# A change to a kernel

A Trainium2 kernel in raw Bass for eight cores. Each change is traced through the code before it is run; then its result is given, and at the end why.

## The inputs

The reference program's inputs, by name, type and shape, before any split over the cores:

~~~text
x: float32 [8, 128, 256]
ctx_2048: float32 [8, 128, 256]
mask_1xSxS2_ff0: float32 [1, 128, 128]
L0_xattn_Wq: float32 [256, 2048]
L0_xattn_bq: float32 [2048]
L0_xattn_Wk: float32 [256, 512]
L0_xattn_bk: float32 [512]
L0_xattn_Wv: float32 [256, 512]
L0_xattn_bv: float32 [512]
L0_xattn_Wo: float32 [2048, 256]
L0_xattn_qn_w: float32 [128]
L0_xattn_kn_w: float32 [128]
L0_ffn_gate_weight: float32 [32, 256]
L0_ffn_gate_up_proj: float32 [32, 192, 256]
L0_ffn_down_proj: float32 [32, 256, 96]
L1_xattn_wq: float32 [256, 256]
L1_xattn_bq: float32 [256]
L1_xattn_wkv: float32 [512, 256]
L1_xattn_bkv: float32 [512]
L1_xattn_wp: float32 [256, 256]
L1_xattn_bp: float32 [256]
L1_ffn_gate_w: float32 [1024, 256]
L1_ffn_gate_b: float32 [1024]
L1_ffn_val_w: float32 [1024, 256]
L1_ffn_val_b: float32 [1024]
L1_ffn_out_w: float32 [256, 1024]
L1_ffn_out_b: float32 [256]
~~~

## The kernel

This version passes the check below. Parts that the changes do not touch are left out, as marked.

~~~python
from contextlib import ExitStack
import concourse.bass as bass
from concourse import mybir
P = 128
BANK = 512
F32 = mybir.dt.float32
F32R = mybir.dt.float32r
BF16 = mybir.dt.bfloat16
ALU = mybir.AluOpType
ACT = mybir.ActivationFunctionType
AX_X = mybir.AxisListType.X
CORES = 8
B, S, D = 8, 128, 256
KC = D // P
NH0, NKV0, HD0 = 16, 4, 128
GH = NH0 // NKV0
NE, TOPK, INTER = 32, 8, 96
THRESHOLD = 0.8
EG = 4
NG = NE // EG
GW = EG * INTER
GT = GW // P
# ... lines 23 to 28 left out
HIDDEN = 4 * D
HALF = HIDDEN // 2
QUARTER = HIDDEN // 4
QUADRANT = 32
HP = QUADRANT // HD1
HT = HIDDEN // P
RND = 12582912.0
LN_EPS, RMS_EPS = 1e-5, 1e-6
WGU = 2 * KC * GW
WDN = GT * D
WM = WGU + WDN
LEAD = 3
AHEAD = 3
# ... lines 42 to 67 stand in the diff
""".split()
def build(nc, io, out):
    with ExitStack() as ctx:
        room = ctx
        def sb(name, shape, dt=F32):
            return room.enter_context(nc.sbuf_tensor(name, shape, dt))
        psum = ctx.enter_context(nc.psum_tensor("psum", [P, 8 * BANK], F32))
        bank = [psum[:, i * BANK:(i + 1) * BANK] for i in range(8)]
        s = {n: ctx.enter_context(nc.semaphore(n)) for n in SIGNALS}
        wq_in = [ctx.enter_context(nc.semaphore(f"wq_in{g}")) for g in range(NKV0)]
        wo_in = [ctx.enter_context(nc.semaphore(f"wo_in{g}")) for g in range(NKV0)]
        wm_in = [ctx.enter_context(nc.semaphore(f"wm_in{g}")) for g in range(NG)]
# ... lines 80 to 87 left out
        wm = sb("wm", [P, NG, WM])
        wf = sb("wf", [P, 3, KC * HIDDEN])
        bias1 = sb("bias1", [P, ROWS])
        ident = sb("ident", [P, P])
        ones = sb("ones", [P, P])
        pos_half = sb("pos_half", [P, 1])
        neg_half = sb("neg_half", [P, 4])
# ... lines 95 to 98 left out
        wsum = sb("wsum", [P, 3])
# ... lines 100 to 103 left out
        mv = sb("mv", [P, 4, 2])
        vpe = sb("vpe", [P, 4])
        rstd = sb("rstd", [P, 4])
        xn = sb("xn", [P, D])
        xn_t = sb("xn_t", [P, 2, KC, S])
        x1 = sb("x1", [P, D])
# ... lines 110 to 113 left out
        wkv0 = sb("wkv0", [P, 2, KC, NKV0 * HD0])
        wq_mask = sb("wq_mask", [P, NKV0 * KC * GH * HD0 + S])
        wq = wq_mask[:, 0:NKV0 * KC * GH * HD0].rearrange("p (g c n) -> p g c n", g=NKV0, c=KC)
        mask = wq_mask[:, NKV0 * KC * GH * HD0:]
        wo = sb("wo", [P, NH0, D])
# ... lines 119 to 129 left out
        sc = sb("sc", [P, 2, GH * S])
        nmax = sb("nmax", [P, NH0])
        prob = sb("prob", [P, 2, GH * S])
        rsum = sb("rsum", [P, NH0])
        rinv = sb("rinv", [P, NH0])
        probn = sb("probn", [P, 2, GH * S])
        p_t = sb("p_t", [P, 2, GH * S])
# ... lines 137 to 142 stand in the diff
        cum_inv = sb("cum_inv", [P, 1])
        active = sb("active", [P, TOPK])
        kept = sb("kept", [P, TOPK])
        kept_sum = sb("kept_sum", [P, 1])
# ... lines 147 to 159 stand in the diff
        whole = sb("whole", [P, D])
        centred = sb("centred", [P, D + 1])
        by_127 = sb("by_127", [P, D])
# ... lines 163 to 171 stand in the diff
        x4_t = sb("x4_t", [P, KC, S], BF16)
        unit = sb("unit", [P, 3])
        inv_unit = sb("inv_unit", [P, 1])
# ... lines 175 to 201 left out
        prob1 = sb("prob1", [P, NH1, S])
        p1_t = sb("p1_t", [P, 4, HB * S])
        pv1_t = sb("pv1_t", [P, 4, S])
# ... lines 205 to 216 stand in the diff
        hid_rnd = sb("hid_rnd", [P, HIDDEN])
        hid_t = sb("hid_t", [P, HT, S], BF16)
        y = sb("y", [P, D])
        SA, SB, TURN, QA, QB, PT, OT, ACC = 0, 7, 2, 4, 5, 6, 3, 1
# ... lines 221 to 226 left out
        s1_bank = (bank[4], bank[5], bank[6], bank[7])
        H_BANK = (0, 4, 5, 3)
        turned_quarter = lambda i: by_head(bank[H_BANK[i]][:, 0:QUARTER], QUARTER // P)
# ... lines 230 to 236 stand in the diff
            if g in SPLIT_DOWN:
                engine.wait_ge(s["h_split"], SPLIT_DOWN.index(g) + 1)
            else:
# ... lines 240 to 242 left out
        def down_place(g):
            if g < PAIRED:
                return wdh[:, :], wdl[:, :]
            i, half = divmod(g - PAIRED, 2)
            at = slice(half * WDN, (half + 1) * WDN)
# ... lines 248 to 250 left out
        heads = lambda g: slice(g * GH, (g + 1) * GH)
        @block.sync
        def _(sp):
            sp.dma_start(first[:, :], io["first"]).then_inc(s["first_in"], 16)
            sp.dma_start(wkv0[:, 0], io["wk0"]).then_inc(s["wk_in"], 16)
            for g in range(NKV0 - 1):
                sp.dma_start(wq[:, g], io["wq"][g]).then_inc(wq_in[g], 16)
            sp.dma_start(wq_mask[:, (NKV0 - 1) * KC * GH * HD0:], io["wq_mask"]).then_inc(wq_in[NKV0 - 1], 16)
            sp.dma_start(wf[:, 0, :], io["gate_w"]).then_inc(s["wf_in0"], 16)
            sp.dma_start(wkv0[:, 1], io["wv0"]).then_inc(s["wv_in"], 16)
            sp.dma_start(wf[:, 1, :], io["val_w"]).then_inc(s["wf_in1"], 16)
# ... lines 262 to 268 stand in the diff
            sp.dma_start(bias1[:, :], io["bias1"].partition_broadcast(P)).then_inc(s["bias1_in"], 16)
            sp.wait_ge(s["done"], 1)
            sp.dma_start(out, y[:, :]).then_inc(s["out_stored"], 16)
            sp.wait_ge(s["out_stored"], 16)
        @block.tensor
        def _(pe):
            def turn(to, src, n, signal):
                for c in range(n):
                    last = nc.tensor.transpose(to[:, c * P:(c + 1) * P], src[:, c * P:(c + 1) * P], ident[:, :])
# ... lines 278 to 283 left out
            pe.wait_ge(s["ident"], 2)
            pe.wait_ge(s["xn1"], 1)
            turn(bank[TURN], xn, KC, "x1_turned")
            pe.wait_ge(s["bk_in"], 16)
            nc.tensor.matmul(bank[SA], ones[:, :], bk_row[:, :], start=True, stop=False)
            keep_clock(WARM_KEYS, bank[QA])
            pe.wait_ge(s["first_in"], 16)
            pe.wait_ge(s["wk_in"], 16)
# ... lines 292 to 294 left out
            def queries(g):
                if g == 0:
                    pe.wait_ge(s["x1_kept"], 1)
# ... lines 298 to 389 left out
            def weight_sizes(to, first, end):
                pe.wait_ge(s["wsum"], end)
                nc.tensor.matmul(to[:, first:end], ones[:, :], wsum[:, first:end], start=True, stop=True).then_inc(s["gamma_made"], 1)
            out_projection(1, 0, GH)
            pe.wait_ge(s["scores_read"], NKV0)
# ... lines 395 to 400 left out
            pe.wait_ge(s["p_kept"], NKV0)
            for j in range(2):
                for r in range(KC):
                    for c in range(KC):
                        last = nc.tensor.transpose(bank[(SA, PT)[j]][:, c * D + r * P:c * D + (r + 1) * P],
                                                   wqp[:, j * KC + r, c * P:(c + 1) * P], ident[:, :])
                last.then_inc(s["wqp_turned"], 1)
            pe.wait_ge(s["xn2"], 1)
# ... lines 409 to 415 stand in the diff
                last = nc.tensor.matmul(bank[TURN][:, D:D + NE], xn_t[:, 1, c, :], gate_t[:, c, :], start=c == 0, stop=c == KC - 1)
            last.then_inc(s["logits"], 1)
            def gate_up(g):
                pe.wait_ge(wm_in[g], 16)
                if g == 0:
                    pe.wait_ge(s["o_kept"], NKV0)
# ... lines 422 to 425 left out
                if g == 2:
                    pe.wait_ge(s["gamma_ready"], 1)
                if g >= 3:
                    pe.wait_ge(s["weighed"], g - 2)
                if g >= LEAD:
                    pe.wait_ge(s["x_lo"], 1)
                    for half in range(2):
                        pe.wait_ge(s["wgu_lo"], 2 * (g - LEAD) + half + 1)
                        for c in range(KC):
                            at = slice((half * KC + c) * GW, (half * KC + c + 1) * GW)
# ... lines 436 to 442 left out
                for half in range(2):
                    for c in range(KC):
                        at = (half * KC + c) * GW
# ... lines 446 to 448 left out
            def turn_hidden(g):
# ... lines 450 to 459 left out
                turn(turned_bank(g), h0[:, g % 3], GT, "h_turned")
            def down(g):
                wait_kept(pe, g)
                to = bank[ACC][:, 0:D]
                if g not in SPLIT_DOWN:
# ... lines 465 to 471 stand in the diff
                    for t in range(GT):
                        high, low = (w[:, t * D:(t + 1) * D] for w in place)
                        h_high, h_low = (h[:, g % 2, t * P:(t + 1) * P] for h in (hh, hl))
                        nc.tensor.matmul(to, h_high, high, start=False, stop=False)
                        nc.tensor.matmul(to, h_high, low, start=False, stop=False)
                        last = nc.tensor.matmul(to, h_low, high, start=False, stop=g == NG - 1 and t == GT - 1)
                last.then_inc(s["down"], 1)
            for g in range(AHEAD):
                gate_up(g)
            for g in range(NG - AHEAD):
# ... lines 482 to 484 left out
                    turn_hidden(PAIRED + 1)
                down(g)
            for g in range(NG - AHEAD, NG):
# ... lines 488 to 494 stand in the diff
                for j in range(4):
                    nc.tensor.matmul(place(j, c), q1_bias[quadrant(j), c, :], kd[quadrant(j), c, :, :], start=True, stop=False)
# ... lines 497 to 506 stand in the diff
            for j in range(KC):
                if q1_bank[j] is bank[0]:
                    pe.wait_ge(s["gamma_ready"], 2)
# ... lines 510 to 512 left out
                last.then_inc(s["q1_made"], 1)
            def scores1(c):
# ... lines 515 to 517 left out
                last.then_inc(s["s1"], 1)
            def turn_probs1(j):
                for r in range(HB):
                    if j < 3 and r == 0:
                        pe.wait_ge(s["s1_exp"], j + 1)
                    if j == 3 and r % HP == 0:
                        pe.wait_ge(s["s1_exp"], j + 1 + r // HP)
                    last = nc.tensor.transpose(p1_bank[j][:, r * S:(r + 1) * S], prob1[:, j * HB + r, :], ident[:, :])
                last.then_inc(s["p1_turned"], 1)
            def attend1(j):
                if j < 3:
                    pe.wait_ge(s["p1_kept0"], j + 1)
                else:
                    pe.wait_ge(s["p1_kept1"], 1)
# ... lines 532 to 560 left out
            pe.wait_ge(s["o_ready"], 1)
            turn(bank[TURN], whole, KC, "o_turned")
            pe.wait_ge(s["o1_kept"], 1)
            pe.wait_ge(s["wp_split"], 2)
# ... lines 565 to 568 left out
            last.then_inc(s["out1"], 1)
# ... lines 570 to 573 left out
            nc.tensor.transpose(bank[UNITS][0:3 * QUADRANT, 0:P], units[:, :], ident[:, :]).then_inc(s["x4_turned"], 1)
            pe.wait_ge(s["x4_kept"], 1)
            pe.wait_ge(s["wf_ready"], 1)
            for half in range(2):
                at = slice(half * HALF, (half + 1) * HALF)
                for c in range(KC):
                    nc.tensor.matmul(s1_bank[half], x4_t[:, c, :], w_ffn[:, 0, c * HIDDEN:][:, at], start=c == 0, stop=False)
                if half == 0:
# ... lines 582 to 588 stand in the diff
                    pe.wait_ge(s["val_b_split"], 3)
                nc.tensor.matmul(s1_bank[2 + half], units_t[:, :], val_b[:, at], start=False, stop=True).then_inc(s["mm_val"], 1)
            keep_clock(WARM_HIDDEN, bank[TURN])
            for quarter, signal, n in ((0, "h_ready0", 1), (3, "h_ready1", 1), (1, "h_ready0", 2), (2, "h_ready0", 2)):
                pe.wait_ge(s[signal], n)
# ... lines 594 to 600 stand in the diff
                                            start=i == 0 and r == 0, stop=i == 3 and r == HT // 4 - 1)
            last.then_inc(s["ffn_out"], 1)
        @block.vector
        def _(dve):
            steps = [0]
            def chained(ins):
                steps[0] += 1
                ins.then_inc(s["chain"], 1)
                dve.wait_ge(s["chain"], steps[0])
            def moments(n, src):
                i = n - 1
                chained(nc.vector.bn_stats(stats[:, i, :], src))
                chained(nc.vector.bn_aggr(mv[:, i, :], stats[:, i, :]))
            def variance(n):
                i = n - 1
                nc.vector.tensor_scalar(vpe[:, i:i + 1], mv[:, i, 1:2], LN_EPS, None, ALU.add).then_inc(s[f"vpe{n}"], 1)
            def normed(n, src):
# ... lines 618 to 636 stand in the diff
            moments(1, x[:, :])
            variance(1)
            normed(1, x).then_inc(s["xn1"], 1)
            nc.vector.scalar_tensor_tensor(key_scale[:, :], cols[:, QN], float(HD0) ** 0.5, cols[:, KN], ALU.mult, ALU.mult
                                           ).then_inc(s["key_scale"], 1)
            dve.wait_ge(s["head_mask"], 3)
            nc.vector.tensor_reduce(pair_mask[:, :], head_mask[:, :].rearrange("p (i j) -> p j i", j=HP), AX_X, ALU.add
                                    ).then_inc(s["pair_mask"], 1)
            def key_sums():
                dve.wait_ge(s["keys0"], K_SQ)
                chained(nc.vector.tensor_reduce(k_sum[:, 0, :], by_head(k_sq[:, :], NKV0), AX_X, ALU.add))
                nc.vector.tensor_scalar(k_sum[:, 1, :], k_sum[:, 0, :], HD0 * RMS_EPS, None, ALU.add).then_inc(s["keys0"], 1)
            def scale_keys():
                dve.wait_ge(s["keys0"], K_NORM)
                nc.vector.tensor_tensor(by_head(k_scaled[:, :], NKV0), by_head(bank[SA], NKV0), spread(k_norm[:, :], HD0),
                                        ALU.mult).then_inc(s["keys0"], 1)
            def keep_queries(g):
                dve.wait_ge(s["q_made"], g + 1)
                nc.vector.tensor_tensor(by_head(q_t[:, g, :], GH), by_head(q_bank[g % 2], GH),
                                        spread(cols[:, g * GH:(g + 1) * GH], S), ALU.add).then_inc(s["q_kept"], 1)
            def query_sums(g):
                dve.wait_ge(s["ssq"], g + 1)
                nc.vector.tensor_scalar(q_eps[:, heads(g)], bank[TURN][:, D + g * GH:D + (g + 1) * GH], HD0 * RMS_EPS, None,
                                        ALU.add).then_inc(s["q_eps"], 1)
            def masked_scores(g):
                dve.wait_ge(s["scores"], g + 1)
                dve.wait_ge(s["q_norm"], g + 1)
                if g == 0:
                    dve.wait_ge(wq_in[NKV0 - 1], 16)
# ... lines 666 to 679 left out
            def scales_of_wqp():
                dve.wait_ge(s["wqp_in"], 16)
                for j in range(2):
                    last = nc.vector.tensor_reduce(w_amax[:, j * KC:(j + 1) * KC], wqp[:, j * KC:(j + 1) * KC, :], AX_X, ALU.max,
                                                   apply_absolute_value=True)
# ... lines 685 to 728 left out
            def gammas(n, at):
                dve.wait_ge(s["gamma_made"], n)
                chained(nc.vector.tensor_scalar(gamma[:, at], sums_of_wf[n - 1][:, at], 1.0 / (D * HIDDEN), 1e-5, ALU.mult, ALU.max))
                nc.vector.reciprocal(ginv[:, at], gamma[:, at]).then_inc(s["gamma_ready"], 1)
            def clipped_wf(j):
                dve.wait_ge(s["wf_raw"], j + 1)
                nc.vector.tensor_scalar(wf[:, j, :], wf[:, j, :], RND + 1.0, RND - 1.0, ALU.min, ALU.max).then_inc(s["wf_clipped"], 1)
            def ternary_wf(j):
# ... lines 737 to 743 stand in the diff
            chained(nc.vector.bn_stats(stats[:, 1, :], x1[:, :]))
            chained(nc.vector.bn_aggr(mv[:, 1, :], stats[:, 1, :]))
            nc.vector.tensor_scalar(xn[:, :], x1[:, :], mv[:, 1, 0:1], None, ALU.subtract).then_inc(s["xn2"], 1)
            nc.vector.tensor_scalar(vpe[:, 1:2], mv[:, 1, 1:2], LN_EPS, None, ALU.add).then_inc(s["vpe2"], 1)
# ... lines 748 to 756 stand in the diff
            dve.wait_ge(s["rstd2"], 1)
            chained(nc.vector.tensor_reduce(r_max[:, :], bank[TURN][:, D:D + NE], AX_X, ALU.max, negate=True))
            nc.vector.tensor_tensor(r_max[:, :], r_max[:, :], rstd[:, 1:2], ALU.mult).then_inc(s["r_max"], 1)
# ... lines 760 to 762 left out
            chained(nc.vector.tensor_tensor_scan(cum[:, 1:], top[:, :], top[:, :], 0.0, ALU.add, ALU.bypass))
            chained(nc.vector.reciprocal(cum_inv[:, :], cum[:, TOPK:]))
            chained(nc.vector.tensor_scalar(active[:, :], cum[:, 0:TOPK], cum_inv[:, 0:1], THRESHOLD, ALU.mult, ALU.is_lt))
# ... lines 766 to 776 left out
            def weighed_gate_times_up(g):
# ... lines 778 to 780 left out
                for e in range(EG):
                    at = slice(e * INTER, (e + 1) * INTER)
# ... lines 783 to 785 left out
            def low_gate_up(g, half):
                dve.wait_ge(s["wgu_hi"], 2 * (g - LEAD) + half + 1)
                at = slice(half * WGU // 2, (half + 1) * WGU // 2)
                nc.vector.tensor_tensor(wgl[:, g % 2, at], wm[:, g, at], wgh[:, g % 2, at].bitcast(F32), ALU.subtract
                                        ).then_inc(s["wgu_lo"], 1)
            def low_down(g):
                dve.wait_ge(s["wdn_hi"], SPLIT_DOWN.index(g) + 1)
                high, low = down_place(g)
                nc.vector.tensor_tensor(low, wm[:, g, WGU:], high.bitcast(F32), ALU.subtract).then_inc(s["wdn_lo"], 1)
# ... lines 795 to 821 left out
            weighed_gate_times_up(6)
            low_down(5)
            low_hidden(5)
# ... lines 825 to 835 stand in the diff
            for c in range(KC):
# ... lines 837 to 842 stand in the diff
                first = (0 if c else 4) + 2 * pair
                if n == 0:
                    for j in range(2):
                        two = psum[:, (first + j) * BANK:(first + j) * BANK + HP * S].rearrange("p (u k) -> p u k", u=HP)
                        nc.vector.tensor_reduce(nmax1[:, j * HP:(j + 1) * HP], two, AX_X, ALU.max, negate=True).then_inc(s["s1_max"], 1)
                    return
                four = psum[:, first * BANK:(first + 2) * BANK].rearrange("p (j u k) -> p j u k", j=2, u=4)[:, :, 0:HP]
                nc.vector.tensor_reduce(nmax1[:, n * HB:(n + 1) * HB].rearrange("p (j i) -> p j i", j=2), four, AX_X, ALU.max,
                                        negate=True).then_inc(s["s1_max"], 1)
            def keep_probs1(j):
                dve.wait_ge(s["p1_turned"], j + 1)
                nc.vector.tensor_copy(p1_t[:, j, :], p1_bank[j]).then_inc(s["p1_kept0"], 1)
            def keep_values1(j):
                dve.wait_ge(s["pv1"], j + 1)
                nc.vector.tensor_copy(pv1_t[:, j, :], p1_bank[j][:, 0:S]).then_inc(s["pv1_kept0"], 1)
            def weighted_values(pair):
                dve.wait_ge(s["pv1_turned"], pair + 1)
# ... lines 860 to 862 left out
                nc.vector.tensor_tensor(by_head(o1[:, pair * P:(pair + 1) * P], HALF1), part[:, :, 0:HD1], spread(rinv1[:, h], HD1),
                                        ALU.mult).then_inc(s["o1_made"], 1)
# ... lines 865 to 884 left out
            nc.vector.tensor_scalar(whole[:, :], o1_127[:, :], inv[:, 1:2], RND, ALU.mult, ALU.add).then_inc(s["o_ready"], 1)
# ... lines 886 to 906 left out
            floor = nc.vector.tensor_scalar(hid[:, HIDDEN + 1:], inv_unit[:, :], ratio[:, 0:1], 1e-5, ALU.mult, ALU.mult)
            ternary_wf(2)
            chained(floor)
            def hidden(half):
                dve.wait_ge(s["gate_silu"], half + 1)
                dve.wait_ge(s["mm_val"], half + 1)
                at = slice(half * HALF, (half + 1) * HALF)
# ... lines 914 to 936 left out
        def _(act):
# ... lines 938 to 953 left out
            def exps(g):
# ... lines 955 to 957 left out
                for r in range(GH):
                    h = g * GH + r
                    last = nc.scalar.activation(prob[:, g % 2, r * S:(r + 1) * S], sc[:, g % 2, r * S:(r + 1) * S], ACT.Exp,
                                                bias=nmax[:, h:h + 1], accum_out=rsum[:, h:h + 1])
                last.then_inc(s["exps"], 1)
            def keep_probs(g):
# ... lines 964 to 966 left out
                nc.scalar.activation(p_t[:, g % 2], bank[PT], ACT.Copy).then_inc(s["p_kept"], 1)
            def keep_out(g):
# ... lines 969 to 971 left out
                nc.scalar.activation(o_t[:, g % 2], bank[OT], ACT.Identity, bias=cols[:, BV0][:, g:g + 1]).then_inc(s["o_kept"], 1)
            keep_x(1)
            act.wait_ge(s["keys0"], K_MADE)
            nc.scalar.activation(k_sq[:, :], bank[SA], ACT.Square).then_inc(s["keys0"], 1)
# ... lines 976 to 979 left out
            def sizes(j):
                act.wait_ge(s[f"wf_in{j}"], 16)
                act.wait_ge(s["q_made"], 2 if j == 0 else NKV0)
                if j == 2:
# ... lines 984 to 990 stand in the diff
            exps(0)
            squares(3)
# ... lines 993 to 998 stand in the diff
            keep_probs(1)
            exps(3)
            keep_probs(2)
# ... lines 1002 to 1004 left out
            for c in range(KC):
                last = nc.scalar.activation(k1_t[:, c, :], bank[QA][:, c * S:(c + 1) * S], ACT.Identity, bias=cols[:, BK1][:, c:c + 1])
            last.then_inc(s["k1_kept"], 1)
# ... lines 1008 to 1013 stand in the diff
            keep_x(2)
            act.wait_ge(s["x2_kept"], 1)
            nc.scalar.activation(xh[:, :, :], xn_t[:, 1], ACT.Copy).then_inc(s["x_hi"], 1)
            for j in range(2):
                act.wait_ge(s["wqp_turned"], j + 1)
                nc.scalar.activation((wq_whole, wp_t)[j][:, :, :], by_head(bank[(SA, PT)[j]], KC), ACT.Copy).then_inc(s["wqp_kept"], 1)
            act.wait_ge(s["r_max"], 1)
            nc.scalar.activation(r_ex[:, 0:NE], bank[TURN][:, D:D + NE], ACT.Exp, bias=r_max[:, 0:1], scale=rstd[:, 1:2]).then_inc(s["ex"], 1)
            nc.scalar.activation(seen[:, 1:2], ident[:, 0:1], ACT.Silu)
            def silus(g):
# ... lines 1024 to 1026 left out
                nc.scalar.activation(silu[:, g % 2, :], gu_bank[g % 3][0][:, 0:GW], ACT.Silu, scale=rstd[:, 1:2]).then_inc(s["silu"], 1)
            def keep_hidden(g):
                act.wait_ge(s["h_turned"], g + 1)
                if g >= 2:
                    act.wait_ge(s["down"], g - 1)
                if g not in SPLIT_DOWN:
                    nc.scalar.activation(h0_t[:, g % 2, :], turned_bank(g)[:, 0:GW], ACT.Copy).then_inc(s["h_kept"], 1)
                else:
                    nc.scalar.activation(hh[:, g % 2, :], turned_bank(g)[:, 0:GW], ACT.Copy).then_inc(s["h_hi"], 1)
            def high_gate_up(g, half):
# ... lines 1037 to 1039 left out
                at = slice(half * WGU // 2, (half + 1) * WGU // 2)
                nc.scalar.activation(wgh[:, g % 2, at], wm[:, g, at], ACT.Copy).then_inc(s["wgu_hi"], 1)
            def high_down(g):
# ... lines 1043 to 1047 left out
                nc.scalar.activation(down_place(g)[0], wm[:, g, WGU:], ACT.Copy).then_inc(s["wdn_hi"], 1)
# ... lines 1049 to 1074 left out
            high_down(5)
            silus(7)
            keep_hidden(5)
# ... lines 1078 to 1086 stand in the diff
            nc.scalar.activation(x3_t[:, :, :], by_head(bank[TURN][:, 0:D], KC), ACT.Copy, bias=-RND).then_inc(s["x3_kept"], 1)
            raw_wf(2)
            def exps1(n):
                c, pair = divmod(n, 2)
                for r in range(HB):
                    if r % HP == 0:
                        act.wait_ge(s["s1_max"], r // HP + 1 if n == 0 else n + 2)
                    h = n * HB + r
                    src = score_bank[c][2 * pair + r // HP][:, r % HP * S:(r % HP + 1) * S]
                    last = nc.scalar.activation(prob1[:, h, :], src, ACT.Exp, bias=nmax1[:, h:h + 1])
                    if r == HB - 1 or n == 3 and r == HP - 1:
# ... lines 1098 to 1127 stand in the diff
                nc.scalar.activation(gate_s[:, half * HALF:(half + 1) * HALF], s1_bank[half], ACT.Silu, scale=unit[:, 0:1]
                                     ).then_inc(s["gate_silu"], 1)
            for half in range(2):
                at = slice(half * HALF, (half + 1) * HALF)
                act.wait_ge(s["hid_dve"], half + 1)
                nc.scalar.activation(hid_127[:, at], hid[:, at], ACT.Copy, scale=127.0).then_inc(s["hid_by_127"], 1)
# ... lines 1134 to 1137 left out
            for i, quarter in ((0, 0), (2, 1)):
                act.wait_ge(s["hid_turned"], i + 1)
                nc.scalar.activation(turned_place(quarter), turned_quarter(quarter), ACT.Copy, bias=-RND).then_inc(s["hid_kept1"], 1)
        @block.gpsimd
        def _(pool):
            nc.gpsimd.memset(ident[:, :], 0.0).then_inc(s["ident"], 1)
            nc.gpsimd.memset(pos_half[:, :], 0.5).then_inc(s["powers"], 1)
            nc.gpsimd.memset(neg_half[:, :], -0.5).then_inc(s["powers"], 1)
            pool.wait_ge(s["ident"], 1)
            nc.gpsimd.affine_select(out=ident[:, :], in_=ident[:, :], compare_op=ALU.not_equal, fill=1.0,
                                    base=0, pattern=[[-1, P]], channel_multiplier=1).then_inc(s["ident"], 1)
            def inverse_std(n):
                i = n - 1
                pool.wait_ge(s[f"vpe{n}"], 1)
                nc.gpsimd.tensor_tensor(rstd[:, i:i + 1], vpe[:, i:i + 1], neg_half[:, 0:1], ALU.pow).then_inc(s[f"rstd{n}"], 1)
# ... lines 1153 to 1164 left out
            def normed_probs(g):
# ... lines 1166 to 1168 left out
                nc.gpsimd.tensor_tensor(by_head(probn[:, g % 2], GH), by_head(prob[:, g % 2], GH), spread(rinv[:, heads(g)], S),
                                        ALU.mult).then_inc(s["probs"], 1)
            pool.wait_ge(s["keys0"], K_SUMS)
            nc.gpsimd.tensor_tensor(k_norm[:, :], k_sum[:, 1, :], neg_half[:, :], ALU.pow).then_inc(s["keys0"], 1)
# ... lines 1173 to 1180 left out
            def spread_keys(c):
                keys = k1_t[:, c, :].rearrange("p (o e) -> p o e", o=1).broadcast_to([P, HP, S])
                nc.gpsimd.tensor_tensor(kd[:, c], keys, spread(pair_mask[:, :], S), ALU.mult).then_inc(s["keys1"], 1)
            pool.wait_ge(s["first_in"], 16)
# ... lines 1185 to 1189 left out
            inverse_std(2)
            pool.wait_ge(s["gate_up"], 1)
            nc.gpsimd.memset(v1b[:, :], 1.0).then_inc(s["v1_ready"], 1)
            pool.wait_ge(s["weighed"], NG)
            nc.gpsimd.memset(units[:, :], 0.0).then_inc(s["units_zeroed"], 1)
            pool.wait_ge(s["bias1_in"], 16)
            pool.wait_ge(s["v1_kept"], 1)
# ... lines 1197 to 1219 stand in the diff
            nc.gpsimd.tensor_tensor(std4[:, :], squares4[:, 1:2], pos_half[:, :], ALU.pow).then_inc(s["std4"], 1)
            pool.wait_ge(s["x4_ready"], 2)
            nc.gpsimd.tensor_tensor(x3b[:, :], x3[:, :], bias1[:, BO], ALU.add).then_inc(s["x3_biased"], 1)
def lay_out(i):
    import numpy as np
    a = {n: np.asarray(w) for n, w in i.items()}
    def chunked(w):
        return w.reshape(-1, P, w.shape[1]).transpose(1, 0, 2)
    wq = chunked(a["L0_xattn_Wq"]).reshape(P, KC, NKV0, GH * HD0).transpose(2, 0, 1, 3)
    cols = np.concatenate([
        a["L0_xattn_bq"].reshape(NH0, HD0).T, a["L0_xattn_bv"].reshape(NKV0, HD0).T,
        a["L0_xattn_qn_w"][:, None], a["L0_xattn_kn_w"][:, None],
        a["L1_xattn_bq"].reshape(KC, P).T, a["L1_xattn_bkv"][:D].reshape(KC, P).T], axis=1)
    gu = a["L0_ffn_gate_up_proj"]
# ... lines 1234 to 1247 stand in the diff
    return [{**shared, "in_first": np.ascontiguousarray(first[b])} for b in range(CORES)]
def kernel(**inputs):
    import numpy as np
    import concourse.bacc as bacc
# ... lines 1252 to 1254 left out
    io = {n[3:]: nc.dram_tensor(n, w.shape, mybir.dt.from_np(w.dtype), kind="ExternalInput").ap() for n, w in maps[0].items()}
# ... lines 1256 to 1259 left out
~~~

## The check

Each version is built for the chip and then run in the instruction-level simulator with its race detector on. The run must end, and the outputs must be finite and agree with the reference within bounds. A version can fail by a data race, a semaphore race, a deadlock, NaN or inf, wrong values, a read of memory that it has not written, or a refusal by the build. The simulator fills memory that was never written with NaN and refuses most reads of bytes that still belong to an earlier tile.

## Change 1, to the kernel above

~~~diff
--- before.py
+++ after.py
@@ -42,26 +42,26 @@
 PAIRED = 4
 SPLIT_DOWN = (1, 3, 4, 5)
 WHOLE_DOWN = tuple(g for g in range(NG) if g not in SPLIT_DOWN)
-WARM_START, WARM_KEYS, WARM_QUERY, WARM_MAXIMA, WARM_NORM, WARM_PROBS, WARM_OUT, WARM_HIDDEN = 11, 1, 8, 1, 9, 2, 5, 10
+WARM_START, WARM_KEYS, WARM_QUERY, WARM_MAXIMA, WARM_NORM, WARM_PROBS, WARM_OUT, WARM_HIDDEN = 11, 1, 4, 1, 8, 2, 5, 10
 BQ0, BV0, QN, KN, BQ1, BK1 = (slice(a, a + n) for a, n in ((0, NH0), (16, NKV0), (20, 1), (21, 1), (22, KC), (24, KC)))
 COLS = 26
-BV1, BP, BG, BVAL, BO = (slice(a, a + n) for a, n in (
-    (0, D), (D, D), (2 * D, HIDDEN), (2 * D + HIDDEN, HIDDEN), (2 * D + 2 * HIDDEN, D)))
-ROWS = 3 * D + 2 * HIDDEN
+BV1, BP, BO = (slice(a, a + D) for a in (0, D, 2 * D))
+ROWS = 3 * D
+BG, BVAL = slice(0, HIDDEN), slice(HIDDEN, 2 * HIDDEN)
 K_MADE, K_SQ, K_SUMS, K_NORM, K_SCALED, K_TURNED, K_KEPT = range(1, 8)
 SIGNALS = """
-first_in bk_in wk_in wv_in wkv1_in wqp_in bias1_in wf_in0 wf_in1 wf_in2 out_stored
+first_in bk_in wk_in wv_in wkv1_in wqp_in bias1_in rows_in wf_in0 wf_in1 wf_in2 out_stored
 ident ones bk_zeroed head_mask powers key_scale
-vpe1 rstd1 xn1 x1_turned x1_kept vpe2 rstd2 xn2 x2_turned x2_kept vpe3 rstd3 std4
+vpe1 rstd1 xn1 x1_turned x1_kept vpe2 rstd2 xn2 x2_turned x2_kept rstd3 std4
 keys0 v_made v_kept
 q_made q_kept q_sq ssq q_eps q_norm scores scores_read maxima exps sums_inverted probs p_turned p_kept pv o_kept y0 x1_added
 logits r_max ex x_hi x_lo wgu_hi wgu_lo wdn_hi wdn_lo
 gate_up silu weighed h_turned h_hi h_split h_kept down
 k1_made k1_kept v1_made v1_kept v1_ready pair_mask keys1
 wqp_scale wqp_ready wqp_turned wqp_kept wp_split units_zeroed
-wsum gamma_made gamma_ready wf_raw wf_clipped wf_ready
-x3_scale x3_ready x3_turned x3_kept q1_made q1_kept0 q1_kept1 s1 s1_max s1_exp p1_turned p1_kept0 p1_kept1
-pv1 pv1_kept0 pv1_kept1 pv1_turned o1_made o1_by_127 o_ready o_turned o1_kept out1 x2_biased x3_added
+wsum gamma_made gamma_ready wf_raw wf_clipped wf_ready wf1_ready
+x2_summed x3_centred x3_by_127 x3_var x3_scale x3_ready x3_turned x3_kept q1_made q1_kept0 q1_kept1 s1 s1_max s1_exp p1_turned p1_kept0 p1_kept1
+pv1 pv1_kept0 pv1_kept1 pv1_turned o1_made o1_by_127 o_ready o_turned o1_kept out1 x3_added
 unit x4_centred x4_by_127 x4_var x4_ready x4_turned x4_kept mm_gate mm_val gate_b_split val_b_split gate_silu
 h_inv h_ready0 h_ready1 hid_dve hid_by_127 hid_turned hid_kept0 hid_kept1 ffn_out x3_biased done
 chain
@@ -137,6 +137,14 @@
         o_t = sb("o_t", [P, 2, GH * S])
         layer0.close()
         room = ctx
+        w_ffn = sb("w_ffn", [P, 3, KC * HIDDEN], BF16)
+        gate_b = sb("gate_b", [3 * QUADRANT, HIDDEN], F32R)
+        val_b = sb("val_b", [3 * QUADRANT, HIDDEN], F32R)
+        kd = sb("kd", [P, KC, HP, S])
+        q1_bias = sb("q1_bias", [P, KC, S])
+        gamma = sb("gamma", [P, 3])
+        ginv = sb("ginv", [P, 3])
+        ratio = sb("ratio", [P, 3])
         r_max = sb("r_max", [P, 1])
         top = sb("top", [P, TOPK])
         cum = sb("cum", [P, TOPK + 1])
@@ -147,13 +155,8 @@
         kept_inv = sb("kept_inv", [P, 2])
         find = sb("find", [P, TOPK])
         comb = sb("comb", [P, NE])
-        kd = sb("kd", [P, KC, HP, S])
         wq_whole = sb("wq_whole", [P, KC, D], BF16)
         wp_t = sb("wp_t", [P, KC, D])
-        q1_bias = sb("q1_bias", [P, KC, S])
-        gamma = sb("gamma", [P, 3])
-        ginv = sb("ginv", [P, 3])
-        w_ffn = sb("w_ffn", [P, 3, KC * HIDDEN], BF16)
         amax = sb("amax", [P, 4])
         scale = sb("scale", [P, 4])
         inv = sb("inv", [P, 4])
@@ -163,9 +166,11 @@
         squares4 = sb("squares4", [P, 2])
         x3_sum = sb("x3_sum", [P, 1])
         std4 = sb("std4", [P, 1])
-        ratio = sb("ratio", [P, 3])
         nmax1 = sb("nmax1", [P, NH1])
         rinv1 = sb("rinv1", [P, NH1])
+        x2 = sb("x2", [P, D])
+        x2_sum = sb("x2_sum", [P, 1])
+        squares3 = sb("squares3", [P, 2])
         x2b = sb("x2b", [P, D])
         x3 = sb("x3", [P, D])
         x3b = sb("x3b", [P, D])
@@ -205,12 +210,10 @@
         wp_hi = sb("wp_hi", [P, KC, D], F32R)
         wp_lo = sb("wp_lo", [P, KC, D], F32R)
         o1_127 = sb("o1_127", [P, D])
-        val_b = sb("val_b", [3 * QUADRANT, HIDDEN], F32R)
         attention1.close()
         room = ctx
         units = sb("units", [P, 3 * QUADRANT])
         units_t = sb("units_t", [3 * QUADRANT, P], F32R)
-        gate_b = sb("gate_b", [3 * QUADRANT, HIDDEN], F32R)
         gate_s = sb("gate_s", [P, HIDDEN])
         hid = sb("hid", [P, HIDDEN + 2])
         hid_127 = sb("hid_127", [P, HIDDEN])
@@ -230,7 +233,7 @@
         turned_place = lambda i: hid_t[:, i * HT // 4:(i + 1) * HT // 4, :]
         UNITS = 6
         sums_of_wf = (bank[SB], bank[0][:, 2 * S:])
-        val_row = wm[QUADRANT:QUADRANT + 1, 1, HIDDEN:2 * HIDDEN]
+        ffn_rows = wkv0[:, :, :, :].rearrange("p j c n -> p (j c n)")
         third = lambda a: a[QUADRANT:QUADRANT + 1]
         block = ctx.enter_context(nc.Block())
         def wait_kept(engine, g):
@@ -262,7 +265,7 @@
             sp.dma_start(wkv1_gate[:, :], io["wkv1"]).then_inc(s["wkv1_in"], 16)
             sp.dma_start(wqp[:, :, :], io["wqp"]).then_inc(s["wqp_in"], 16)
             for g in range(NKV0):
-                sp.dma_start(wo[:, heads(g), :], io["wo"][:, heads(g), :]).then_inc(wo_in[g], 16)
+                sp.dma_start(wo[:, heads(g), :], io["wo"][g]).then_inc(wo_in[g], 16)
             for g in range(NG):
                 sp.dma_start(wm[:, g, :], io["wm"][g]).then_inc(wm_in[g], 16)
             sp.dma_start(wf[:, 2, :], io["out_w"]).then_inc(s["wf_in2"], 16)
@@ -409,7 +412,6 @@
             pe.wait_ge(s["q_eps"], NKV0)
             turn(bank[TURN], xn, KC, "x2_turned")
             pe.wait_ge(s["x1_added"], 1)
-            nc.tensor.matmul(bank[ACC][:, 0:D], ident[:, :], x1[:, :], start=True, stop=False)
             pe.wait_ge(s["x2_kept"], 1)
             pe.wait_ge(s["wkv1_in"], 16)
             for c in range(KC):
@@ -465,7 +467,7 @@
                     for t in range(GT):
                         at = WGU + t * D
                         last = nc.tensor.matmul(to, h0_t[:, g % 2, t * P:(t + 1) * P], wm[:, g, at:at + D],
-                                                start=False, stop=g == NG - 1 and t == GT - 1)
+                                                start=g == 0 and t == 0, stop=g == NG - 1 and t == GT - 1)
                 else:
                     pe.wait_ge(s["wdn_lo"], SPLIT_DOWN.index(g) + 1)
                     place = down_place(g)
@@ -488,7 +490,6 @@
                 if g + 1 < NG:
                     turn_hidden(g + 1)
                 down(g)
-            weight_sizes(sums_of_wf[1], 2, 3)
             quadrant = lambda j: slice(j * QUADRANT, (j + 1) * QUADRANT)
             place = lambda j, c: score_bank[c][j][:, 0:HP * S]
             def biased_scores1(c):
@@ -497,10 +498,11 @@
             pe.wait_ge(s["keys1"], KC)
             biased_scores1(0)
             keep_clock(WARM_QUERY, bank[TURN])
+            weight_sizes(sums_of_wf[1], 2, 3)
             pe.wait_ge(s["x3_ready"], 1)
             turn(bank[TURN], whole, KC, "x3_turned")
             pe.wait_ge(s["x3_kept"], 1)
-            pe.wait_ge(s["x2_biased"], 1)
+            pe.wait_ge(s["x2_summed"], 1)
             nc.tensor.matmul(bank[ACC][:, 0:S], ones[:, :], diag[:, :], start=True, stop=True).then_inc(s["x3_turned"], 1)
             pe.wait_ge(s["x3_kept"], 2)
             pe.wait_ge(s["wqp_kept"], 2)
@@ -582,7 +584,7 @@
                     pe.wait_ge(s["x4_kept"], 2)
                     pe.wait_ge(s["gate_b_split"], 2)
                 nc.tensor.matmul(s1_bank[half], units_t[:, :], gate_b[:, at], start=False, stop=True).then_inc(s["mm_gate"], 1)
-                pe.wait_ge(s["wf_ready"], 2)
+                pe.wait_ge(s["wf1_ready"], KC * (half + 1))
                 for c in range(KC):
                     nc.tensor.matmul(s1_bank[2 + half], x4_t[:, c, :], w_ffn[:, 1, c * HIDDEN:][:, at], start=c == 0, stop=False)
                 if half == 0:
@@ -594,7 +596,7 @@
                 turn(bank[H_BANK[quarter]], hid_rnd[:, quarter * QUARTER:(quarter + 1) * QUARTER], QUARTER // P, "hid_turned")
             for i, (quarter, signal, n) in enumerate(((0, "hid_kept1", 1), (3, "hid_kept0", 1), (1, "hid_kept1", 2), (2, "hid_kept0", 2))):
                 pe.wait_ge(s[signal], n)
-                pe.wait_ge(s["wf_ready"], 3)
+                pe.wait_ge(s["wf_ready"], 2)
                 for r in range(HT // 4):
                     c = quarter * HT // 4 + r
                     last = nc.tensor.matmul(bank[ACC][:, 0:D], hid_t[:, c, :], w_ffn[:, 2, c * D:(c + 1) * D],
@@ -618,19 +620,19 @@
                 i = n - 1
                 dve.wait_ge(s[f"rstd{n}"], 1)
                 return nc.vector.tensor_scalar(xn[:, :], src[:, :], mv[:, i, 0:1], rstd[:, i:i + 1], ALU.subtract, ALU.mult)
-            def normed_and_quantised(src, floor):
+            def normed_and_quantised():
                 a = amax[:, 0:1]
-                moments(3, src)
-                ins = nc.vector.tensor_scalar(centred[:, 0:D], src, mv[:, 2, 0:1], None, ALU.subtract)
-                variance(3)
-                chained(ins)
-                chained(nc.vector.tensor_reduce(a, centred[:, 0:D], AX_X, ALU.max, apply_absolute_value=True))
-                chained(nc.vector.tensor_scalar(a, a, 1.0 / 127.0, floor * LN_EPS ** 0.5, ALU.mult, ALU.max))
+                nc.vector.scalar_tensor_tensor(x2[:, :], bank[ACC][:, 0:D], 1.0, x1[:, :], ALU.mult, ALU.add, accum_out=x2_sum[:, :]
+                                               ).then_inc(s["x2_summed"], 1)
+                dve.wait_ge(s["x2_summed"], 1)
+                nc.vector.tensor_scalar(centred[:, 0:D], x2[:, :], 256.0, x2_sum[:, 0:1], ALU.mult, ALU.subtract).then_inc(s["x3_centred"], 1)
+                dve.wait_ge(s["x3_centred"], 1)
+                chained(nc.vector.tensor_reduce(a, centred[:, :], AX_X, ALU.max, apply_absolute_value=True))
                 chained(nc.vector.reciprocal(inv[:, 0:1], a))
-                rounded = nc.vector.tensor_scalar(whole[:, :], centred[:, 0:D], inv[:, 0:1], RND, ALU.mult, ALU.add)
+                dve.wait_ge(s["x3_by_127"], 1)
+                nc.vector.tensor_scalar(whole[:, :], by_127[:, :], inv[:, 0:1], RND, ALU.mult, ALU.add).then_inc(s["x3_ready"], 1)
                 dve.wait_ge(s["rstd3"], 1)
-                nc.vector.tensor_scalar(scale[:, 0:1], a, rstd[:, 2:3], None, ALU.mult).then_inc(s["x3_scale"], 1)
-                return rounded
+                nc.vector.tensor_scalar(scale[:, 0:1], a, rstd[:, 2:3], 256.0 ** -1 / 127.0, ALU.mult, ALU.mult).then_inc(s["x3_scale"], 1)
             nc.vector.memset(ones[:, :], 1.0).then_inc(s["ones"], 1)
             nc.vector.memset(bk_row[:, :], 0.0).then_inc(s["bk_zeroed"], 1)
             dve.wait_ge(s["first_in"], 16)
@@ -737,7 +739,17 @@
                 dve.wait_ge(s["wf_clipped"], j + 1)
                 nc.vector.tensor_scalar(w_ffn[:, j, :], wf[:, j, :], RND, None, ALU.subtract).then_inc(s["wf_ready"], 1)
             gammas(1, slice(0, 2))
+            dve.wait_ge(s["gamma_ready"], 1)
+            nc.vector.tensor_tensor(ratio[:, 0:1], gamma[:, 0:1], ginv[:, 1:2], ALU.mult).then_inc(s["val_b_split"], 1)
+            nc.vector.tensor_scalar(ratio[:, 2:3], ginv[:, 0:1], 256.0 * 127.0, None, ALU.mult)
             keep_out(3)
+            dve.wait_ge(s["gate_b_split"], 1)
+            low_row = third(gate_b)
+            nc.vector.tensor_tensor(low_row, third(ffn_rows)[:, BG], low_row.bitcast(F32), ALU.subtract).then_inc(s["gate_b_split"], 1)
+            dve.wait_ge(s["val_b_split"], 2)
+            low_row = third(val_b)
+            nc.vector.scalar_tensor_tensor(low_row, third(ffn_rows)[:, BVAL], third(ratio)[:, 0:1], low_row.bitcast(F32), ALU.mult, ALU.subtract
+                                           ).then_inc(s["val_b_split"], 1)
             dve.wait_ge(s["y0"], NKV0)
             nc.vector.tensor_tensor(x1[:, :], x[:, :], bank[ACC][:, 0:D], ALU.add).then_inc(s["x1_added"], 1)
             dve.wait_ge(s["x1_added"], 1)
@@ -748,9 +760,6 @@
             def low_x():
                 dve.wait_ge(s["x_hi"], 1)
                 nc.vector.tensor_tensor(xl[:, :, :], xn_t[:, 1], xh[:, :, :].bitcast(F32), ALU.subtract).then_inc(s["x_lo"], 1)
-            dve.wait_ge(s["gamma_ready"], 1)
-            nc.vector.tensor_tensor(ratio[:, 0:1], gamma[:, 0:1], ginv[:, 1:2], ALU.mult).then_inc(s["val_b_split"], 1)
-            nc.vector.tensor_scalar(ratio[:, 2:3], ginv[:, 0:1], 256.0 * 127.0, None, ALU.mult)
             nc.vector.memset(r_ex[:, NE:], -1.0)
             nc.vector.memset(cum[:, 0:1], 0.0)
             dve.wait_ge(s["logits"], 1)
@@ -825,11 +834,9 @@
             weighed_gate_times_up(7)
             clipped_wf(1)
             ternary_wf(0)
-            ternary_wf(1)
+            chained(nc.vector.memset(centred[:, D:], 127.0 * 256.0 * 1e-8 * LN_EPS ** 0.5))
             dve.wait_ge(s["down"], NG)
-            x2 = bank[ACC][:, 0:D]
-            normed_and_quantised(x2, 1e-8).then_inc(s["x3_ready"], 1)
-            nc.vector.tensor_tensor(x2b[:, :], x2, bias1[:, BP], ALU.add).then_inc(s["x2_biased"], 1)
+            normed_and_quantised()
             gammas(2, slice(2, 3))
             dve.wait_ge(s["x3_turned"], 2)
             chained(nc.vector.tensor_copy(token_scale[:, :], bank[ACC][:, 0:S]))
@@ -837,6 +844,8 @@
                 dve.wait_ge(s["q1_made"], c + 1)
                 nc.vector.scalar_tensor_tensor(q1_t[:, c, :], q1_bank[c][:, 0:S], w_scale[:, c:c + 1], token_scale[:, :],
                                                ALU.mult, ALU.mult).then_inc(s[f"q1_kept{c}"], 1)
+            dve.wait_ge(s["bias1_in"], 16)
+            nc.vector.tensor_tensor(x2b[:, :], x2[:, :], bias1[:, BP], ALU.add)
             def largest1(n):
                 c, pair = divmod(n, 2)
                 dve.wait_ge(s["s1"], c + 1)
@@ -984,7 +993,7 @@
                     act.wait_ge(s["down"], 1)
                     own, src = wm[:, 0, 0:KC * HIDDEN], wf[:, j, :]
                 else:
-                    own, src = wq[:, j * KC:(j + 1) * KC], wf[:, j, :].rearrange("p (g c n) -> p g c n", g=KC, c=KC)
+                    own, src = wq[:, 0:KC], wf[:, j, :].rearrange("p (g c n) -> p g c n", g=KC, c=KC)
                 nc.scalar.activation(own, src, ACT.Abs, accum_out=wsum[:, j:j + 1]).then_inc(s["wsum"], 1)
             sizes(0)
             act.wait_ge(s["first_in"], 16)
@@ -993,6 +1002,8 @@
             exps(1)
             act.wait_ge(s["v_made"], 1)
             nc.scalar.activation(v[:, :], bank[ACC], ACT.Copy).then_inc(s["v_kept"], 1)
+            for j in range(3):
+                act.dma_start(ffn_rows[j * QUADRANT:j * QUADRANT + 1, :], io["ffn_rows"]).then_inc(s["rows_in"], 16)
             keep_probs(0)
             exps(2)
             keep_out(0)
@@ -1008,6 +1019,11 @@
             def raw_wf(j):
                 act.wait_ge(s["gamma_ready"], 2 if j == 2 else 1)
                 nc.scalar.activation(wf[:, j, :], wf[:, j, :], ACT.Copy, bias=RND, scale=ginv[:, j:j + 1]).then_inc(s["wf_raw"], 1)
+            act.wait_ge(s["rows_in"], 48)
+            act.wait_ge(s["wsum"], 2)
+            nc.scalar.activation(gate_b[:, :], ffn_rows[0:3 * QUADRANT, BG], ACT.Copy).then_inc(s["gate_b_split"], 1)
+            act.wait_ge(s["val_b_split"], 1)
+            nc.scalar.activation(val_b[:, :], ffn_rows[0:3 * QUADRANT, BVAL], ACT.Copy, scale=ratio[0:3 * QUADRANT, 0:1]).then_inc(s["val_b_split"], 1)
             raw_wf(0)
             act.wait_ge(s["v1_made"], 1)
             nc.scalar.activation(v1[:, :], bank[QB][:, 0:D], ACT.Copy).then_inc(s["v1_kept"], 1)
@@ -1078,9 +1094,14 @@
             nc.scalar.activation(seen[:, 0:1], ident[:, 0:1], ACT.Exp)
             keep_hidden(6)
             keep_hidden(7)
-            act.wait_ge(s["bias1_in"], 16)
-            nc.scalar.activation(gate_b[:, :], bias1[0:3 * QUADRANT, BG], ACT.Copy).then_inc(s["gate_b_split"], 1)
             sizes(2)
+            act.wait_ge(s["down"], NG)
+            nc.scalar.activation(wp_hi[:, :, :], wp_t[:, :, :], ACT.Copy).then_inc(s["wp_split"], 1)
+            act.wait_ge(s["x2_summed"], 1)
+            nc.scalar.activation(xn[:, :], x2[:, :], ACT.Square, bias=x2_sum[:, 0:1], scale=-256.0, accum_out=squares3[:, 0:1]
+                                 ).then_inc(s["x3_var"], 1)
+            act.wait_ge(s["x3_centred"], 1)
+            nc.scalar.activation(by_127[:, :], centred[:, 0:D], ACT.Copy, scale=127.0).then_inc(s["x3_by_127"], 1)
             act.wait_ge(s["x3_scale"], 1)
             nc.scalar.activation(diag[:, :], ident[:, :], ACT.Copy, scale=scale[:, 0:1]).then_inc(s["x3_kept"], 1)
             act.wait_ge(s["x3_turned"], 1)
@@ -1098,30 +1119,35 @@
                         last.then_inc(s["s1_exp"], 1)
             for j in range(4):
                 exps1(j)
-            nc.scalar.activation(wp_hi[:, :, :], wp_t[:, :, :], ACT.Copy).then_inc(s["wp_split"], 1)
             act.wait_ge(s["p1_turned"], 4)
             nc.scalar.activation(p1_t[:, 3, :], p1_bank[3], ACT.Copy).then_inc(s["p1_kept1"], 1)
             for j in range(2, 4):
                 act.wait_ge(s["pv1"], j + 1)
                 nc.scalar.activation(pv1_t[:, j, :], p1_bank[j][:, 0:S], ACT.Copy).then_inc(s["pv1_kept1"], 1)
+            def ternary_piece(i):
+                c, half = i % KC, i // KC
+                at = slice(c * HIDDEN + half * HALF, c * HIDDEN + (half + 1) * HALF)
+                act.wait_ge(s["wf_clipped"], 2)
+                nc.scalar.activation(w_ffn[:, 1, at], wf[:, 1, at], ACT.Copy, bias=-RND).then_inc(s["wf1_ready"], 1)
             for n in range(1, 3):
                 at = slice((n - 1) * P, n * P)
                 act.wait_ge(s["o1_made"], n)
                 nc.scalar.activation(o1_127[:, at], o1[:, at], ACT.Copy, scale=127.0).then_inc(s["o1_by_127"], 1)
+                ternary_piece(n - 1)
             act.wait_ge(s["o_turned"], 1)
             nc.scalar.activation(o1_t[:, :, :], by_head(bank[TURN][:, 0:D], KC), ACT.Copy, bias=-RND).then_inc(s["o1_kept"], 1)
-            act.wait_ge(s["val_b_split"], 1)
-            nc.scalar.activation(val_b[:, :], bias1[0:3 * QUADRANT, BVAL], ACT.Copy, scale=ratio[0:3 * QUADRANT, 0:1]).then_inc(s["val_b_split"], 1)
             nc.scalar.activation(seen[:, 1:2], ident[:, 0:1], ACT.Silu)
             act.wait_ge(s["x3_added"], 1)
             nc.scalar.activation(hid_127[:, 0:D], x3[:, :], ACT.Square, bias=x3_sum[:, 0:1], scale=-256.0, accum_out=squares4[:, 0:1]
                                  ).then_inc(s["x4_var"], 1)
             act.wait_ge(s["x4_centred"], 1)
             nc.scalar.activation(by_127[:, :], centred[:, 0:D], ACT.Copy, scale=127.0).then_inc(s["x4_by_127"], 1)
+            ternary_piece(2)
             act.wait_ge(s["x4_turned"], 1)
             nc.scalar.activation(x4_t[:, :, :], by_head(bank[TURN][:, 0:D], KC), ACT.Copy, bias=-RND).then_inc(s["x4_kept"], 1)
             act.wait_ge(s["x4_turned"], 2)
             nc.scalar.activation(units_t[:, :], bank[UNITS][0:3 * QUADRANT, 0:P], ACT.Copy).then_inc(s["x4_kept"], 1)
+            ternary_piece(3)
             for half in range(2):
                 act.wait_ge(s["unit"], 1)
                 act.wait_ge(s["mm_gate"], half + 1)
@@ -1197,23 +1223,14 @@
             pool.wait_ge(s["v1_ready"], 1)
             values = by_head(v1b[:, :], NH1)[:, :, 0:HD1]
             nc.gpsimd.tensor_tensor(values, by_head(v1[:, :], NH1), by_head(bias1[:, BV1], NH1), ALU.add).then_inc(s["v1_ready"], 1)
-            inverse_std(3)
-            pool.wait_ge(s["x3_ready"], 1)
+            pool.wait_ge(s["x3_var"], 1)
+            nc.gpsimd.tensor_scalar(squares3[:, 1:2], squares3[:, 0:1], 256.0 ** -3, LN_EPS, ALU.mult, ALU.add).then_inc(s["x3_var"], 1)
+            pool.wait_ge(s["x3_var"], 2)
+            nc.gpsimd.tensor_tensor(rstd[:, 2:3], squares3[:, 1:2], neg_half[:, 0:1], ALU.pow).then_inc(s["rstd3"], 1)
             pool.wait_ge(s["rstd3"], 1)
-            pool.wait_ge(s["gate_b_split"], 1)
-            low_row = gate_b[QUADRANT:QUADRANT + 1, :]
-            nc.gpsimd.tensor_tensor(low_row, bias1[QUADRANT:QUADRANT + 1, BG], low_row.bitcast(F32), ALU.subtract
-                                    ).then_inc(s["gate_b_split"], 1)
-            pool.wait_ge(s["gate_b_split"], 2)
-            pool.wait_ge(s["val_b_split"], 1)
-            nc.gpsimd.tensor_scalar(val_row, third(bias1)[:, BVAL], third(ratio)[:, 0:1], None, ALU.mult).then_inc(s["gate_b_split"], 1)
-            pool.wait_ge(s["gate_b_split"], 3)
             pool.wait_ge(s["wp_split"], 1)
             nc.gpsimd.tensor_tensor(wp_lo[:, :, :], wp_t[:, :, :], wp_hi[:, :, :].bitcast(F32), ALU.subtract).then_inc(s["wp_split"], 1)
             pool.wait_ge(s["wp_split"], 2)
-            pool.wait_ge(s["val_b_split"], 2)
-            nc.gpsimd.tensor_tensor(third(val_b), val_row, third(val_b).bitcast(F32), ALU.subtract).then_inc(s["val_b_split"], 1)
-            pool.wait_ge(s["val_b_split"], 3)
             pool.wait_ge(s["x4_var"], 1)
             nc.gpsimd.tensor_scalar(squares4[:, 1:2], squares4[:, 0:1], 256.0 ** -3, LN_EPS, ALU.mult, ALU.add).then_inc(s["x4_var"], 1)
             pool.wait_ge(s["x4_var"], 2)
@@ -1234,14 +1251,15 @@
     inner = [w.reshape(NG, GW, KC, P).transpose(0, 3, 2, 1).reshape(NG, P, KC * GW) for w in (gu[:, :INTER], gu[:, INTER:])]
     down = a["L0_ffn_down_proj"].transpose(0, 2, 1).reshape(NG, GT, P, D).transpose(0, 2, 1, 3).reshape(NG, P, GT * D)
     shared = {
-        "wk0": chunked(a["L0_xattn_Wk"]), "wv0": chunked(a["L0_xattn_Wv"]), "wo": chunked(a["L0_xattn_Wo"]),
+        "wk0": chunked(a["L0_xattn_Wk"]), "wv0": chunked(a["L0_xattn_Wv"]), "wo": chunked(a["L0_xattn_Wo"]).reshape(P, NKV0, GH, D).transpose(1, 0, 2, 3),
         "wq": wq[:NKV0 - 1], "wq_mask": np.concatenate([wq[NKV0 - 1].reshape(P, -1), a["mask_1xSxS2_ff0"][0]], axis=1),
         "bk": a["L0_xattn_bk"][None], "wm": np.concatenate([*inner, down], axis=2),
         "wkv1": np.concatenate([chunked(w).reshape(P, -1) for w in (a["L1_xattn_wkv"].T, a["L0_ffn_gate_weight"].T)], axis=1),
         "wqp": np.concatenate([w.reshape(KC, P, D) for w in (a["L1_xattn_wq"], a["L1_xattn_wp"])]).transpose(1, 0, 2),
         "gate_w": chunked(a["L1_ffn_gate_w"].T).reshape(P, -1), "val_w": chunked(a["L1_ffn_val_w"].T).reshape(P, -1),
         "out_w": chunked(a["L1_ffn_out_w"].T).reshape(P, -1),
-        "bias1": np.concatenate([a["L1_xattn_bkv"][D:], a["L1_xattn_bp"], a["L1_ffn_gate_b"], a["L1_ffn_val_b"], a["L1_ffn_out_b"]]),
+        "bias1": np.concatenate([a["L1_xattn_bkv"][D:], a["L1_xattn_bp"], a["L1_ffn_out_b"]]),
+        "ffn_rows": np.concatenate([a["L1_ffn_gate_b"], a["L1_ffn_val_b"]])[None],
     }
     shared = {f"in_{n}": np.ascontiguousarray(w) for n, w in shared.items()}
     first = [np.concatenate([a["x"][b], chunked(a["ctx_2048"][b].T).reshape(P, -1), cols], axis=1) for b in range(CORES)]
~~~

### Trace

1. Hunks in order.
- Constants: warm counts shrink; BV1, BP, BO become three D slices, ROWS = 768; BG, BVAL index a 2048-wide row. Signals: `rows_in`, `wf1_ready`, `x2_summed`, `x3_centred`, `x3_by_127`, `x3_var` in; `vpe3`, `x2_biased` out.
- Allocation: `w_ffn`, `gate_b`, `val_b`, `kd`, `q1_bias`, `gamma`, `ginv`, `ratio` move to the front after `layer0.close()`; `x2`, `x2_sum`, `squares3` are new.
- `ffn_rows` views `wkv0`; `val_row` goes.
- `wo` is indexed by group in DRAM.
- PE: the identity matmul on ACC goes, `start=g == 0 and t == 0`; `weight_sizes(...,2,3)` moves; waits on `x2_summed`, `wf1_ready`, `wf_ready` 2.
- DVE: new quantiser, low rows of the biases, `ratio` earlier, `ternary_wf(1)` gone, `x2b` later.
- ACT: `own` is `wq[:, 0:KC]`; three DMAs; bias copies early; `wp_hi` early; square, by-127, `ternary_piece`.
- Pool: `squares3`, `rstd3`; bias work gone. Host: `wo`, `bias1`, `ffn_rows`.

2. Shapes. `wkv0` per partition is 2*2*512 = 2048 floats = 2*HIDDEN, so the view holds BG 0:1024 and BVAL 1024:2048. The host row is [1, 2048]. `bias1` concatenates three D rows, matching 0, 256, 512. `wo`: [P,16,D] to [P,4,4,D], transposed to [4,P,4,D]; entry g is [P,4,D]. All agree.

3. Is `wkv0` free when ACT's DMAs write rows 0, 32, 64? ACT passed K_MADE before `k_sq`, and passes `act.wait_ge(s["v_made"], 1)` before the DMAs. Both matmul groups had read their weights. The three DMAs share `rows_in`, but the only printed wait is 48, the full sum, so no partial count can be mistaken. The copy reads partitions 0 to 95; rows other than 0, 32, 64 hold old weights, finite, and meet zero rows of `units_t`.

4. Overlay. Assuming `wkv0` opens the layer-0 room (the opening line is left out): `wkv0` 0..8192, `wq_mask` 8192..25088. New: `w_ffn` 0..12288, `gate_b` 12288..16384, `val_b` 16384..20480, `kd` 20480..22528, `q1_bias` 22528..23552, then `gamma`, `ginv`, `ratio` near 23552. So `w_ffn[:,0:2]` lies over `ffn_rows`, `w_ffn[:,2]` over wq group 0, `gate_b` over group 1.
- `sizes(0)` and `sizes(1)` write groups 0 and 1, 8192..16384. `sizes(0)` waits `q_made` 2, `sizes(1)` waits 4: readers gone. The old j=1 target would have hit `gamma`; the new one does not.
- `gate_b` comes after `act.wait_ge(s["wsum"], 2)`, so the scratch writes have landed.
- `val_b` and the gammas sit on groups 2 and 3, read before `q_made` 4, which `wsum` 2 follows.
- `ternary_wf(0)` overwrites the gate row late on DVE, after DVE itself waited `val_b_split` 2 and did its low rows. ACT pieces write bytes 4096..8192 after `wf_clipped` 2, which DVE signals after its low val row.
- `sizes(0)` to `sizes(1)` is the same engine writing the same bytes. ScalarE is strict FIFO; `keep_probs(0)` and later waits stand between if `sizes(1)` is in the omitted lines near 1002.

5. `kd` and `q1_bias` over wq group 3: `kd` needs `k1_kept`, whose matmul follows all queries. The `q1_bias` writer is left out; no visible line contradicts it.

6. Bias semaphores. `gate_b_split`: ACT 1, DVE waits 1 and makes 2, PE waits 2. `val_b_split`: DVE ratio 1, ACT waits 1 and makes 2, DVE waits 2 and makes 3, PE waits 3. Each increment follows the previous, so no ambiguity. The low row is bias*ratio minus the rounded high. All DVE inputs start at partition 32, one quadrant.

7. Could DVE's new wait block a cycle? It stands after `keep_out(3)` and before `y0`. ACT needs `rows_in`, its own `wsum` 2 and `val_b_split` 1, the last made before `keep_out(3)`. ACT reaches this after `k1_kept`. PE must produce k1 before it waits `xn2`: ACT's k1 precedes `keep_x(2)` and no k1 matmul stands between `xn2` and the `x2_kept` wait. No `y0` dependency of k1 is printed. No cycle shows.

8. ACC. Down group 0 is not in SPLIT_DOWN, so `start=g == 0 and t == 0` opens the bank; t=1 adds; g=1 split adds with start=False; g=7, t=2 stops. The old sum is read before: PE waits `x1_added`. The residual returns in `scalar_tensor_tensor(x2, ACC, 1.0, x1)`: one PSUM and one SBUF tensor, legal. PE overwrites ACC 0:S only after `x2_summed`.

9. Moved `weight_sizes`: it writes `bank[0]` column 258 with start=True while `biased_scores1(0)` is open. Does it clear those bits? `first = (0 if c else 4)` puts c=0 scores in banks 4 to 7, so bank 0 holds no open group. `q1_bank` on bank 0 waits `gamma_ready` 2, whose DVE read is done.

10. Arithmetic. centred = 256*x2 − sum = 256(x−mean). Its square sums to 256^3 times the variance; Pool multiplies by 256**-3 and adds eps. whole = 127*centred/a + RND. scale = a*rstd/(256*127). The floor 127*256*1e-8*sqrt(eps) matches the old floor, written and chained into column D before the D+1-wide reduce.

11. Waits in that chain. DVE waits its own `x2_summed` before reading the accumulator output, and `x3_centred` before the reduce; the reciprocal is chained; `x3_by_127` gates `whole`. ACT's square overwrites `xn`, whose PE reader ended before `x2_turned`. Pool waits `x3_var` 1, then 2, then `rstd3`; each has a producer. ACT waits `x3_scale` only after giving `x3_var` and `x3_by_127`. `x3_turned` 1 then 2 keep their order. `x2b` is written after `bias1_in` and read far later on DVE; its reader is left out.

12. Pieces: i=0,1 cover half 0 of c 0,1; i=2,3 half 1. PE waits 2 then 4. `wf_ready` now counts ternary 0 and 2, so 1 and 2. Piece 3 precedes the `mm_gate` wait and needs only `wf_clipped` 2: no cycle.

13. `wp_hi` early: after `down` NG, so MoE buffers under it are idle for PE. `wp_t` was written by ACT far earlier; banks 0 and 6 must have been handed over since, though the line is left out. Pool writes `wp_lo` after `wp_split` 1. In the last room, `hid_127` sits 4096 bytes lower, but is first written after `x3_added`, when attention is finished.

14. Space: `bias1` loses 8192 bytes, `gate_b` and `val_b` cost 8192 in the outer room, `x2` about 1.1 KiB. The peak cannot be formed. About four more semaphores are taken.

15. Weighing: nothing printed fails. The riskiest new access is ACT's DMA into `wkv0` with its later reuse by `w_ffn`; `v_made`, `rows_in` 48, `val_b_split` 2 and `wf_clipped` 2 guard it. Remaining doubt lies in overlays with omitted lines and the space peak. The forecast is a pass.

Verdict before the run: it passes the check (chance of passing: 80 in 100).

### Result

The version passed the check.

## Why change 1 passed

A near version failed with a data race:

~~~text
RaceCondition: Single-core race (core 0)
WRITE(gate_b) without proper synchronization with prior op WRITE(wq_mask) which is Activation instruction #35, but this WRITE is only synchronized with Activation instructions through #34.
Prior Instruction I-1101 : ACT Activation wait:S[q_made]>=4 out=[dt.float32@wq_mask_set:[[4224, 128], [1, 2048]], dt.float32@wsum_set+1:[[3, 128], [1, 1]]] in=[dt.float32@wf_set+2048:[[6144, 128], [1, 2048]], 0, 1, 0] func=ActivationFunctionType.Abs  update:S[wsum]++1
[cut]
~~~

From that version to this one:

~~~diff
--- before.py
+++ after.py
@@ -1021,4 +1021,5 @@
                 nc.scalar.activation(wf[:, j, :], wf[:, j, :], ACT.Copy, bias=RND, scale=ginv[:, j:j + 1]).then_inc(s["wf_raw"], 1)
             act.wait_ge(s["rows_in"], 48)
+            act.wait_ge(s["wsum"], 2)
             nc.scalar.activation(gate_b[:, :], ffn_rows[0:3 * QUADRANT, BG], ACT.Copy).then_inc(s["gate_b_split"], 1)
             act.wait_ge(s["val_b_split"], 1)
~~~

The easiest place to break was the new overlay. Assuming `wkv0` opens the layer-0 room, `gate_b` takes bytes 12288 to 16384, which is wq group 1. `sizes(1)` uses `wq[:, 0:KC]` as scratch, 2048 floats over groups 0 and 1, bytes 8192 to 16384. Both that write and the copy into `gate_b` run on ACT, and the copy's other printed wait, `act.wait_ge(s["rows_in"], 48)`, counts only DMAs.

In the near version the detector named this pair: the write of `gate_b` against I-1101, the `Abs` activation that waits `q_made` 4 and writes `wq_mask` and `wsum`+1. It is Activation instruction #35, and ACT had synchronised only through #34. The line added is `act.wait_ge(s["wsum"], 2)`, and `wsum` is what I-1101 increments on completion. The second increment therefore proves that the scratch write has landed.

The rule is the message's: for the detector, program order on ACT does not order two writes of the same bytes. The PSUM page calls the ScalarE queue strict FIFO, and the Bass notes say same-engine waits are often required. Neither states that a later ACT write may overtake this one, so harm on a chip is not run. `val_b` waits `val_b_split` 1, which DVE gives after `gamma_ready`, itself downstream of both sizes.

The trace in hindsight. Step 4 decided it: it placed `gate_b` on group 1 and quoted `act.wait_ge(s["wsum"], 2)`.

Step 13 is false in "sits 4096 bytes lower": that holds only within its room. `bias1` loses 8192 bytes, `gate_b` and `val_b` add 8192 outside, `x2`, `x2_sum` and `squares3` add 1036, so the address falls by about 3060, padding aside. Its closing argument, first write after `x3_added`, is unaffected.

Step 4 leaned on "strict FIFO" for `sizes(0)` to `sizes(1)`; the message shows that queue order alone does not satisfy the detector, and the waits between are left out. Steps 5, 7 and 13 also rested on left-out lines, step 4 on the assumed room start. The pass settles the space doubt and, for the detector, those overlays.

To carry over. When a change moves a buffer that ACT writes onto bytes that ACT used as scratch, look for a wait or an explicit drain that covers the scratch instruction's completion before the first new write; queue order alone does not satisfy the race detector.
